# A change to a kernel

A Trainium2 kernel in Tile for eight cores. Each change is traced through the code before it is run; then its result is given, and at the end why.

## The inputs

From the reference program:

~~~python
kernel_name = 'mk_recurrent_d1_jaxref_r8_dbb3de'
_drawn_inputs = setup_float32
def setup_float32(seed: int=0):
    np.random.seed(seed)
    _w = jnp.asarray
    def _L0_attn_setup():
        import jax, jax.numpy as jnp
        import numpy as np
        D_MODEL, NUM_HEADS, D_HEAD, SEQ, BATCH = (128, 16, 64, 512, 1)
        key = jax.random.key(0)
        ks = jax.random.split(key, 5)
        scale = 1.0 / np.sqrt(D_MODEL)
        x = jax.random.normal(ks[0], (BATCH, SEQ, D_MODEL), dtype=jnp.float32)
        W_K = jax.random.normal(ks[1], (NUM_HEADS, D_HEAD, D_MODEL), dtype=jnp.float32) * scale
        W_Q = jax.random.normal(ks[2], (NUM_HEADS, D_HEAD, D_MODEL), dtype=jnp.float32) * scale
        W_V = jax.random.normal(ks[3], (NUM_HEADS, D_HEAD, D_MODEL), dtype=jnp.float32) * scale
        W_O = jax.random.normal(ks[4], (D_MODEL, NUM_HEADS * D_HEAD), dtype=jnp.float32) * scale
        return {'x': x, 'W_K': W_K, 'W_Q': W_Q, 'W_V': W_V, 'W_O': W_O}
    _L0_attn_in = _L0_attn_setup()
    def _L0_ffn_setup():
        import jax, jax.numpy as jnp
        import numpy as np
        HIDDEN = 128
        INTER = 512
        key = jax.random.key(0)
        k1, k2, k3, k4, k5 = jax.random.split(key, 5)
        hidden_states = jax.random.normal(k1, (4, 256, HIDDEN), dtype=jnp.float32)
        W1 = jax.random.normal(k2, (HIDDEN, INTER), dtype=jnp.float32) * (1.0 / np.sqrt(HIDDEN))
        b1 = jax.random.normal(k3, (INTER,), dtype=jnp.float32) * 0.02
        W2 = jax.random.normal(k4, (INTER, HIDDEN), dtype=jnp.float32) * (1.0 / np.sqrt(INTER))
        b2 = jax.random.normal(k5, (HIDDEN,), dtype=jnp.float32) * 0.02
        return {'hidden_states': hidden_states, 'W1': W1, 'b1': b1, 'W2': W2, 'b2': b2}
    _L0_ffn_in = _L0_ffn_setup()
    _d = {'L0_attn_x': _L0_attn_in['x'], 'L0_attn_W_K': _L0_attn_in['W_K'], 'L0_attn_W_Q': _L0_attn_in['W_Q'], 'L0_attn_W_V': _L0_attn_in['W_V'], 'L0_attn_W_O': _L0_attn_in['W_O'], 'L0_ffn_W1': _L0_ffn_in['W1'], 'L0_ffn_b1': _L0_ffn_in['b1'], 'L0_ffn_W2': _L0_ffn_in['W2'], 'L0_ffn_b2': _L0_ffn_in['b2']}
    _x0 = _d['L0_attn_x']
    _d['L0_attn_x'] = jax.random.normal(jax.random.fold_in(jax.random.key(0), 1), (4, 1024, 128), dtype=_x0.dtype)
    del _x0
    return _d
def setup_float32(seed=0):
    import zlib
    import numpy as np
    out = dict(_drawn_inputs(seed))
    spreads = {}
    factors = {'L0_ffn_b1': 8.0, 'L0_ffn_b2': 8.0}
    for name, (base, spread) in spreads.items():
        noise = np.random.default_rng([zlib.crc32(name.encode()), seed]).standard_normal(out[name].shape)
        drawn = base * np.exp(spread * noise) if base else spread * noise
        out[name] = jnp.asarray(drawn.astype(out[name].dtype))
    for name, factor in factors.items():
        out[name] = (out[name] * factor).astype(out[name].dtype)
    return out
def setup_inputs():
    return {k: jnp.asarray(v).astype(jnp.bfloat16) for k, v in setup_float32(0).items()}
~~~

## The kernel

This version passes the check below.

~~~python
import concourse.bass as bass
from concourse import mybir
from concourse.masks import make_identity
BF = mybir.dt.bfloat16
F32 = mybir.dt.float32
ACTF = mybir.ActivationFunctionType
ALU = mybir.AluOpType
ET = mybir.EngineType
def input_shard_spec():
    return {
        "L0_attn_x": (("core_a", "core_b"), None, None),
        "L0_attn_W_K": ("hbm", None, None),
        "L0_attn_W_Q": ("hbm", None, None),
        "L0_attn_W_V": ("hbm", None, None),
        "L0_attn_W_O": (None, "hbm"),
    }
def kernel(tc, ins, outs):
    nc = tc.nc
    x, out = ins["L0_attn_x"], outs[0]
    psum = bass.MemoryType.PSUM
    with (
        tc.tile_pool(name="const", bufs=1) as cp,
        tc.tile_pool(name="work", bufs=2) as wp,
        tc.tile_pool(name="pt", bufs=14) as ptp,
        tc.tile_pool(name="ps_s", bufs=3, space=psum) as ps_s,
        tc.tile_pool(name="ps_z", bufs=1, space=psum) as ps_z,
        tc.tile_pool(name="ps_m", bufs=1, space=psum) as ps_m,
        tc.manual_schedule(engines={ET.PE, ET.Activation, ET.DVE}),
    ):
        xs = cp.tile([128, 4, 2, 128], BF, name="xs")
        xv = x[0].rearrange("(j p t) d -> p j t d", p=128, t=2)
        wq = cp.tile([128, 4, 128], BF, name="wq")
        wk = cp.tile([128, 4, 128], BF, name="wk")
        wv = cp.tile([128, 4, 128], BF, name="wv")
        wo = cp.tile([128, 4, 128], BF, name="wo")
        w1 = cp.tile([128, 4, 128], BF, name="w1")
        w2 = cp.tile([128, 4, 128], BF, name="w2")
        b1 = cp.tile([128, 4], BF, name="b1")
        b2 = cp.tile([128, 128], BF, name="b2")
        def wview(name):
            return ins[name][:, :, :].rearrange("n h d -> (n h) d").rearrange("(c p) d -> p c d", p=128)
        wkv, wqv, wvv = wview("L0_attn_W_K"), wview("L0_attn_W_Q"), wview("L0_attn_W_V")
        nc.sync.dma_start(out=xs[:, 0], in_=xv[:, 0])
        nc.sync.dma_start(out=wk[:, 0], in_=wkv[:, 0])
        nc.sync.dma_start(out=wq[:, 0], in_=wqv[:, 0])
        nc.sync.dma_start(out=xs[:, 1], in_=xv[:, 1])
        nc.sync.dma_start(out=wv[:, 0], in_=wvv[:, 0])
        nc.sync.dma_start(out=xs[:, 2], in_=xv[:, 2])
        nc.sync.dma_start(out=xs[:, 3], in_=xv[:, 3])
        for w, v in ((wk, wkv), (wq, wqv), (wv, wvv)):
            nc.sync.dma_start(out=w[:, 1:4], in_=v[:, 1:4])
        nc.sync.dma_start(out=w1[:], in_=ins["L0_ffn_W1"][:, :].rearrange("h (c i) -> h c i", c=4))
        with nc.allow_non_contiguous_dma("small bias loads"):
            nc.sync.dma_start(out=b1[:], in_=ins["L0_ffn_b1"][:].rearrange("(c i) -> i c", c=4))
            nc.sync.dma_start(out=b2[:], in_=ins["L0_ffn_b2"][:].partition_broadcast(128))
        nc.sync.dma_start(out=w2[:], in_=ins["L0_ffn_W2"][:, :].rearrange("(c i) h -> i c h", c=4))
        nc.sync.dma_start(out=wo[:], in_=ins["L0_attn_W_O"][:, :].rearrange("d (c f) -> d c f", c=4))
        nc.scalar.preload_act_table_set("exp_and_others")
        wz = cp.tile([128, 512], BF, name="wz")
        nc.vector.memset(wz[:], 0.0)
        ident = cp.tile([128, 128], BF, name="ident")
        make_identity(nc, ident[:])
        va = cp.tile([128, 8, 8, 65], BF, name="va")
        nc.gpsimd.memset(va[:, :, :, 64:65], 1.0)
        mv = cp.tile([128, 4, 2, 2], F32, name="mv")
        vpe = cp.tile([128, 4, 2], F32, name="vpe")
        cst = cp.tile([128, 2, 4, 2], F32, name="cst")
        nc.gpsimd.memset(cst[:, 0], 1e-5)
        nc.gpsimd.memset(cst[:, 1], -0.5)
        rstd = cp.tile([128, 4, 2], F32, name="rstd")
        xn = cp.tile([128, 4, 2, 128], BF, name="xn")
        xh = cp.tile([128, 4, 2, 128], F32, name="xh")
        def ln_stat(j):
            sts = []
            for t in range(2):
                st = wp.tile([128, 6], F32, name="st", bufs=8)
                nc.vector.bn_stats(out=st[:], in_=xs[:, j, t])
                sts.append(st)
            for t in range(2):
                nc.vector.bn_aggr(out=mv[:, j, t], in_=sts[t][:])
        def ln_rstd(a, b):
            nc.gpsimd.tensor_tensor(out=vpe[:, a:b], in0=mv[:, a:b, :, 1], in1=cst[:, 0, a:b], op=ALU.add)
            nc.gpsimd.tensor_tensor(out=rstd[:, a:b], in0=vpe[:, a:b], in1=cst[:, 1, a:b], op=ALU.pow)
        def ln_norm(j, eng):
            for t in range(2):
                eng.tensor_scalar(
                    out=xn[:, j, t], in0=xs[:, j, t], scalar1=mv[:, j, t, 0:1], scalar2=rstd[:, j, t : t + 1],
                    op0=ALU.subtract, op1=ALU.mult,
                )
        wkT = cp.tile([128, 4, 128], BF, name="wkT")
        wqT = cp.tile([128, 4, 128], BF, name="wqT")
        wvT = cp.tile([128, 4, 128], BF, name="wvT")
        woT = cp.tile([128, 4, 128], BF, name="woT")
        def evict(engine, dst, src):
            if engine == "act":
                nc.scalar.copy(dst, src)
            else:
                nc.vector.tensor_copy(dst, src)
        def wtrans(jobs):
            n = sum(b - a for _, _, a, b, _, _ in jobs)
            p = ps_s.tile([128, n, 128], BF, name="wtp", tag="s")
            o = 0
            for src, dst, a, b, scale, engine in jobs:
                for c in range(a, b):
                    nc.tensor.transpose(p[:, o + c - a], src[:, c], ident[:])
                if engine == "act":
                    nc.scalar.activation(dst[:, a:b], p[:, o : o + b - a], ACTF.Copy, scale=scale)
                else:
                    nc.vector.tensor_scalar(
                        out=dst[:, a:b], in0=p[:, o : o + b - a], scalar1=scale, scalar2=None, op0=ALU.mult
                    )
                o += b - a
        xnT = cp.tile([128, 1024], BF, name="xnT")
        kq = cp.tile([128, 4, 2, 1024], BF, name="kq")
        def xtrans(jj):
            p = ps_m.tile([128, 2, 128], BF, name="xtp", tag="m")
            for t in range(2):
                nc.tensor.transpose(p[:, t], xn[:, jj, t], ident[:])
            nc.vector.tensor_copy(
                xnT[:, jj * 256 : jj * 256 + 256].rearrange("d (p t) -> d t p", t=2), p[:]
            )
        def kq0(jj, e1, e2):
            p = ps_s.tile([128, 2, 256], F32, name="kq0p", tag="s")
            cols = slice(jj * 256, jj * 256 + 256)
            for k, w in enumerate((wkT, wqT)):
                nc.tensor.matmul(p[:, k], w[:, 0], xnT[:, cols], start=(k == 0), stop=(k == 1), skip_group_check=True)
            if e1 == e2:
                evict(e1, kq[:, 0, :, cols], p[:])
            else:
                evict(e1, kq[:, 0, 0, cols], p[:, 0])
                evict(e2, kq[:, 0, 1, cols], p[:, 1])
        def v0(jj, engine):
            p = ps_m.tile([128, 2, 128], F32, name="v0p", tag="m")
            for t in range(2):
                kt = 2 * jj + t
                nc.tensor.matmul(
                    p[:, t], xnT[:, kt * 128 : kt * 128 + 128], wvT[:, 0],
                    start=(t == 0), stop=(t == 1), skip_group_check=True,
                )
            evict(engine, va[:, 2 * jj : 2 * jj + 2, 0:2, 0:64], p[:].rearrange("p t (h e) -> p t h e", h=2))
        def kqproj(c, half, engine="dve"):
            p = ps_s.tile([128, 2, 512], F32, name="kqp", tag="s")
            cols = slice(half * 512, half * 512 + 512)
            for k, w in enumerate((wkT, wqT)):
                nc.tensor.matmul(p[:, k], w[:, c], xnT[:, cols], start=True, stop=True)
            evict(engine, kq[:, c, :, cols], p[:])
        def vproj(c, engine="dve"):
            p = ps_s.tile([128, 8, 128], F32, name="vp", tag="s")
            for kt in range(8):
                nc.tensor.matmul(
                    p[:, kt], xnT[:, kt * 128 : kt * 128 + 128], wvT[:, c],
                    start=(kt % 4 == 0), stop=(kt % 4 == 3), skip_group_check=True,
                )
            evict(engine, va[:, :, 2 * c : 2 * c + 2, 0:64], p[:].rearrange("p k (h e) -> p k h e", h=2))
        hT = cp.tile([128, 4, 1024], BF, name="hT")
        g = cp.tile([128, 4, 2, 128], F32, name="g")
        def ffn_h(jj):
            p = ps_s.tile([128, 4, 256], F32, name="hp", tag="s")
            cols = slice(jj * 256, jj * 256 + 256)
            for k in range(4):
                nc.tensor.matmul(p[:, k], w1[:, k], xnT[:, cols], start=(k % 2 == 0), stop=(k % 2 == 1), skip_group_check=True)
            for k in range(4):
                nc.vector.tensor_scalar(
                    out=hT[:, k, cols], in0=p[:, k], scalar1=b1[:, k : k + 1], scalar2=0.0,
                    op0=ALU.add, op1=ALU.max,
                )
        def ffn_y(jj):
            p = ps_m.tile([128, 2, 128], F32, name="yp", tag="m")
            for t in range(2):
                for k in range(4):
                    hv = hT[:, k, jj * 256 : jj * 256 + 256].rearrange("i (p t) -> i t p", t=2)
                    nc.tensor.matmul(p[:, t], hv[:, t], w2[:, k], start=(k == 0), stop=(k == 3))
            y = wp.tile([128, 2, 128], F32, name="y")
            nc.vector.tensor_tensor(out=y[:], in0=p[:], in1=b2[:].unsqueeze(1).to_broadcast([128, 2, 128]), op=ALU.add)
            th = wp.tile([128, 2, 128], F32, name="th")
            nc.scalar.activation(th[:], y[:], ACTF.Tanh, scale=0.5)
            yt = wp.tile([128, 2, 128], F32, name="yt")
            nc.gpsimd.tensor_tensor(out=yt[:], in0=th[:], in1=y[:], op=ALU.mult)
            nc.gpsimd.tensor_tensor(out=g[:, jj], in0=yt[:], in1=y[:], op=ALU.add)
        units = []
        for c in range(3):
            for jj in range(4):
                units.append((jj, c, [2 * jj, 2 * jj + 1], True))
                for k in range(0, 2 * jj, 2):
                    units.append((jj, c, [k, k + 1], False))
        for jj in range(4):
            units.append((jj, 3, [2 * jj, 2 * jj + 1], True))
        for jj in range(4):
            for k in range(0, 2 * jj, 2):
                units.append((jj, 3, [k, k + 1], False))
        n = len(units)
        avseq = []
        for c in range(4):
            for jj in range(4):
                grp = [u for u in range(n) if units[u][0] == jj and units[u][1] == c]
                grp = grp[1:] + grp[:1] if c < 3 else grp
                for i, u in enumerate(grp):
                    avseq.append((u, i == 0, i == len(grp) - 1))
        pts = {}
        def scores(u):
            jj, c, kts, diag = units[u]
            p = ps_s.tile([128, 2, 512], F32, name="sp", tag="s")
            for i, kt in enumerate(kts):
                q0 = 128 if (diag and i == 1) else 0
                w = 256 - q0
                for hh in range(2):
                    rows = slice(hh * 64, hh * 64 + 64)
                    nc.tensor.matmul(
                        p[:, hh, i * 256 : i * 256 + w],
                        kq[rows, c, 0, kt * 128 : kt * 128 + 128],
                        kq[rows, c, 1, jj * 256 + q0 : jj * 256 + 256],
                        start=(i == 0), stop=(i == 1), skip_group_check=True,
                    )
            pt = ptp.tile([128, 2, 512], BF, name="pt")
            w = 384 if diag else 512
            nc.scalar.activation(pt[:, :, 0:w], p[:, :, 0:w], ACTF.Exp, scale=0.125)
            if diag:
                v = pt[:].rearrange("p h (s q) -> p h s q", s=2)[:, :, :, 0:128]
                nc.gpsimd.affine_select(
                    out=v, in_=v, pattern=[[0, 2], [0, 2], [1, 128]], compare_op=ALU.is_ge, fill=0.0,
                    base=0, channel_multiplier=-1,
                )
            pts[u] = pt
        cur = {}
        rden = cp.tile([128, 4, 4, 2, 2], F32, name="rden")
        zsb = {}
        ztb = {}
        def av(u, first, last):
            jj, c, kts, diag = units[u]
            if first:
                cur["z"] = ps_z.tile([128, 2, 2, 65], F32, name="zp", tag="z")
            z = cur["z"]
            pt = pts.pop(u)
            st = first
            for i, kt in enumerate(kts):
                for hh in range(2):
                    for t in range(2):
                        if diag and i == 1:
                            if t == 0:
                                continue
                            lhs = pt[:, hh, 256:384]
                        else:
                            lhs = pt[:, hh, i * 256 + t * 128 : i * 256 + t * 128 + 128]
                        nc.tensor.matmul(
                            z[:, t, hh], lhs, va[:, kt, 2 * c + hh], start=st, stop=last and i == 1,
                            skip_group_check=True,
                        )
                        st = False
            if last:
                if jj == 0:
                    zsb[c] = wp.tile([128, 4, 2, 2, 64], BF, name="zs")
                r = rden[:, c, jj]
                nc.vector.reciprocal(r, z[:, :, :, 64])
                nc.vector.tensor_tensor(
                    out=zsb[c][:, jj], in0=z[:, :, :, 0:64], in1=r.unsqueeze(3).to_broadcast([128, 2, 2, 64]), op=ALU.mult
                )
        def ztrans(c, a, b):
            if a == 0:
                ztb[c] = cp.tile([128, 4, 256], BF, name=f"zt{c}")
            p = ps_m.tile([128, b - a, 2, 128], BF, name="ztp", tag="m")
            for jj in range(a, b):
                for t in range(2):
                    nc.tensor.transpose(p[:, jj - a, t], zsb[c][:, jj, t].rearrange("p h e -> p (h e)"), ident[:])
            nc.vector.tensor_copy(ztb[c][:, a:b], p[:].rearrange("p j t q -> p j (t q)"))
        def outproj(jj):
            last = jj == 3
            p = ps_m.tile([128, 2, 128], F32, name="op", tag="m")
            for t in range(2):
                for c in range(4):
                    zv = ztb[c][:, jj].rearrange("f (p t) -> f t p", t=2)
                    nc.tensor.matmul(p[:, t], zv[:, t], woT[:, c], start=(c == 0), stop=(c == 3))
            sg = wp.tile([128, 2, 128], F32, name="sg")
            nc.vector.tensor_tensor(out=sg[:], in0=p[:], in1=g[:, jj], op=ALU.mult)
            mine = wp.tile([128, 256], BF, name="mine", bufs=4)
            (nc.vector if last else nc.gpsimd).tensor_tensor(
                out=mine[:].rearrange("p (t d) -> p t d", t=2), in0=sg[:], in1=xh[:, jj], op=ALU.add
            )
            every = wp.tile([128, 8, 256], BF, name="every", bufs=4)
            with tc.collective(replica_groups=[list(range(8))], shared_outs=[every[:]], sems=1) as cc:
                (recv,) = cc.sems
                inc = cc.remote_dma_broadcast_einops(every[:], mine[:], remote_sem=recv, repeat="R p f -> S p R f")
                cc.wait_inc(recv, inc, acquire=[every[:]])
            ob = wp.tile([128, 4, 256], BF, name="ob", bufs=4)
            ev = every[:].rearrange("p (b h) f -> p b h f", h=2)
            ov = out[:, jj * 256 : jj * 256 + 256, :].rearrange("b (p t) d -> p b (t d)", t=2)
            hs = (slice(0, 2), slice(2, 4)) if last else (slice(0, 4),)
            for h in hs:
                (nc.vector if last else nc.gpsimd).tensor_tensor(out=ob[:, h], in0=ev[:, h, 0], in1=ev[:, h, 1], op=ALU.add)
                nc.sync.dma_start(out=ov[:, h], in_=ob[:, h])
        warm = ps_s.tile([128, 512], F32, name="warm", tag="s")
        for _ in range(8):
            nc.tensor.matmul(warm[:], wz[:, 0:128], wz[:], start=True, stop=True)
        ln_stat(0)
        ln_rstd(0, 1)
        ln_norm(0, nc.vector)
        wtrans([(wk, wkT, 0, 1, 1.0, "act"), (wq, wqT, 0, 1, 1.0, "act")])
        xtrans(0)
        ln_stat(1)
        ln_rstd(1, 2)
        kq0(0, "dve", "act")
        ln_norm(1, nc.gpsimd)
        ln_stat(2)
        ln_stat(3)
        ln_rstd(2, 4)
        ln_norm(2, nc.gpsimd)
        ln_norm(3, nc.gpsimd)
        nc.gpsimd.tensor_scalar(out=xh[:], in0=xs[:], scalar1=0.5, scalar2=0.0, op0=ALU.mult, op1=ALU.add)
        pre = {
            0: [lambda: xtrans(1), lambda: wtrans([(wv, wvT, 0, 1, 1.0, "dve")]), lambda: kq0(1, "act", "dve")],
        }
        fill = {
            0: [
                lambda: v0(0, "act"), lambda: xtrans(2), lambda: kq0(2, "act", "dve"),
                lambda: v0(1, "dve"), lambda: xtrans(3), lambda: kq0(3, "act", "dve"),
                lambda: v0(2, "dve"), lambda: wtrans([(wk, wkT, 1, 4, 1.0, "dve"), (wq, wqT, 1, 4, 1.0, "dve")]),
                lambda: v0(3, "dve"), lambda: kqproj(1, 0),
                lambda: wtrans([(wv, wvT, 1, 4, 1.0, "dve"), (wo, woT, 0, 4, 0.5, "dve")]), lambda: kqproj(1, 1),
            ],
            1: [lambda: vproj(1), lambda: ffn_h(0), lambda: kqproj(2, 0), lambda: ffn_h(1), lambda: kqproj(2, 1), lambda: ffn_y(0), lambda: vproj(2), lambda: ffn_y(1)],
            2: [lambda: ffn_h(2), lambda: kqproj(3, 0), lambda: ffn_h(3), lambda: kqproj(3, 1), lambda: ffn_y(2), lambda: vproj(3), lambda: ffn_y(3)],
            3: [],
        }
        sched = {
            0: 3, 1: 3, 2: 2, 3: 2, 4: 2, 5: 2, 6: 2, 7: 2, 8: 1, 9: 1,
        }
        nvis = n // 2
        ai = 0
        zq = []
        for v in range(nvis + 1):
            c = min(v // 5, 3)
            if v < nvis:
                scores(2 * v)
                if v == 0:
                    for f in pre[0]:
                        f()
                scores(2 * v + 1)
            left = 5 - v % 5
            k = sched.get(v, -(-len(fill[c]) // left))
            todo, fill[c] = fill[c][:k], fill[c][k:]
            q, zq = zq, []
            if todo:
                todo.pop(0)()
            while ai < n and avseq[ai][0] < 2 * v:
                u, first, last = avseq[ai]
                av(u, first, last)
                ai += 1
                if todo:
                    todo.pop(0)()
                if last:
                    zq.append(units[u][:2])
            for f in todo:
                f()
            for jj, c in q:
                if c < 3:
                    if jj == 3:
                        ztrans(c, 0, 4)
                else:
                    ztrans(c, jj, jj + 1)
                    outproj(jj)
        for jj, c in zq:
            ztrans(c, jj, jj + 1)
            outproj(jj)
~~~

## The check

Each version is built for the chip and then run in the instruction-level simulator with its race detector on. The run must end, and the outputs must be finite and agree with the reference within bounds. A version can fail by a data race, a semaphore race, a deadlock, NaN or inf, wrong values, a read of memory that it has not written, or a refusal by the build. The simulator fills memory that was never written with NaN and refuses most reads of bytes that still belong to an earlier tile. Tile gives a tile its slot at its first write; tiles of one tag take their slots in the order in which the code first writes them, while other ready work may be reordered; a deadlock over slots is found when the kernel is built.

## Change 1, to the kernel above

~~~diff
--- before.py
+++ after.py
@@ -1,3 +1,4 @@
+import contextlib
 import concourse.bass as bass
 from concourse import mybir
 from concourse.masks import make_identity
@@ -19,14 +20,19 @@
     x, out = ins["L0_attn_x"], outs[0]
     psum = bass.MemoryType.PSUM
     with (
+        contextlib.ExitStack() as ctx,
         tc.tile_pool(name="const", bufs=1) as cp,
         tc.tile_pool(name="work", bufs=2) as wp,
         tc.tile_pool(name="pt", bufs=14) as ptp,
         tc.tile_pool(name="ps_s", bufs=3, space=psum) as ps_s,
         tc.tile_pool(name="ps_z", bufs=1, space=psum) as ps_z,
         tc.tile_pool(name="ps_m", bufs=1, space=psum) as ps_m,
-        tc.manual_schedule(engines={ET.PE, ET.Activation, ET.DVE}),
+        tc.manual_schedule(engines={ET.PE, ET.Activation, ET.DVE, ET.Pool}),
     ):
+        every = [cp.tile([128, 8, 256], BF, name=f"every{jj}") for jj in range(4)]
+        cc = ctx.enter_context(
+            tc.collective(replica_groups=[list(range(8))], shared_outs=[e[:] for e in every], sems=4)
+        )
         xs = cp.tile([128, 4, 2, 128], BF, name="xs")
         xv = x[0].rearrange("(j p t) d -> p j t d", p=128, t=2)
         wq = cp.tile([128, 4, 128], BF, name="wq")
@@ -55,7 +61,8 @@
             nc.sync.dma_start(out=b2[:], in_=ins["L0_ffn_b2"][:].partition_broadcast(128))
         nc.sync.dma_start(out=w2[:], in_=ins["L0_ffn_W2"][:, :].rearrange("(c i) h -> i c h", c=4))
         nc.sync.dma_start(out=wo[:], in_=ins["L0_attn_W_O"][:, :].rearrange("d (c f) -> d c f", c=4))
-        nc.scalar.preload_act_table_set("exp_and_others")
+        eps = cp.tile([128, 1], F32, name="eps")
+        nc.vector.memset(eps[:], 1e-5)
         wz = cp.tile([128, 512], BF, name="wz")
         nc.vector.memset(wz[:], 0.0)
         ident = cp.tile([128, 128], BF, name="ident")
@@ -81,6 +88,10 @@
         def ln_rstd(a, b):
             nc.gpsimd.tensor_tensor(out=vpe[:, a:b], in0=mv[:, a:b, :, 1], in1=cst[:, 0, a:b], op=ALU.add)
             nc.gpsimd.tensor_tensor(out=rstd[:, a:b], in0=vpe[:, a:b], in1=cst[:, 1, a:b], op=ALU.pow)
+        def ln_rstd0():
+            nc.scalar.activation(vpe[:, 0:1], mv[:, 0:1, :, 1], ACTF.Sqrt, bias=eps[:])
+            nc.scalar.preload_act_table_set("exp_and_others")
+            nc.vector.reciprocal(rstd[:, 0:1], vpe[:, 0:1])
         def ln_norm(j, eng):
             for t in range(2):
                 eng.tensor_scalar(
@@ -262,8 +273,8 @@
                 for t in range(2):
                     nc.tensor.transpose(p[:, jj - a, t], zsb[c][:, jj, t].rearrange("p h e -> p (h e)"), ident[:])
             nc.vector.tensor_copy(ztb[c][:, a:b], p[:].rearrange("p j t q -> p j (t q)"))
+        sems = list(cc.sems)
         def outproj(jj):
-            last = jj == 3
             p = ps_m.tile([128, 2, 128], F32, name="op", tag="m")
             for t in range(2):
                 for c in range(4):
@@ -272,84 +283,92 @@
             sg = wp.tile([128, 2, 128], F32, name="sg")
             nc.vector.tensor_tensor(out=sg[:], in0=p[:], in1=g[:, jj], op=ALU.mult)
             mine = wp.tile([128, 256], BF, name="mine", bufs=4)
-            (nc.vector if last else nc.gpsimd).tensor_tensor(
+            nc.vector.tensor_tensor(
                 out=mine[:].rearrange("p (t d) -> p t d", t=2), in0=sg[:], in1=xh[:, jj], op=ALU.add
             )
-            every = wp.tile([128, 8, 256], BF, name="every", bufs=4)
-            with tc.collective(replica_groups=[list(range(8))], shared_outs=[every[:]], sems=1) as cc:
-                (recv,) = cc.sems
-                inc = cc.remote_dma_broadcast_einops(every[:], mine[:], remote_sem=recv, repeat="R p f -> S p R f")
-                cc.wait_inc(recv, inc, acquire=[every[:]])
+            inc = cc.remote_dma_broadcast_einops(every[jj][:], mine[:], remote_sem=sems[jj], repeat="R p f -> S p R f")
+            cc.wait_inc(sems[jj], inc, acquire=[every[jj][:]])
+        def finish(jj):
             ob = wp.tile([128, 4, 256], BF, name="ob", bufs=4)
-            ev = every[:].rearrange("p (b h) f -> p b h f", h=2)
+            ev = every[jj][:].rearrange("p (b h) f -> p b h f", h=2)
             ov = out[:, jj * 256 : jj * 256 + 256, :].rearrange("b (p t) d -> p b (t d)", t=2)
-            hs = (slice(0, 2), slice(2, 4)) if last else (slice(0, 4),)
-            for h in hs:
-                (nc.vector if last else nc.gpsimd).tensor_tensor(out=ob[:, h], in0=ev[:, h, 0], in1=ev[:, h, 1], op=ALU.add)
+            for h in ((slice(0, 2), slice(2, 4)) if jj == 3 else (slice(0, 4),)):
+                nc.vector.tensor_tensor(out=ob[:, h], in0=ev[:, h, 0], in1=ev[:, h, 1], op=ALU.add)
                 nc.sync.dma_start(out=ov[:, h], in_=ob[:, h])
-        warm = ps_s.tile([128, 512], F32, name="warm", tag="s")
-        for _ in range(8):
-            nc.tensor.matmul(warm[:], wz[:, 0:128], wz[:], start=True, stop=True)
+        warm = ps_z.tile([128, 512], F32, name="warm", tag="z")
+        def dummy(k):
+            for _ in range(k):
+                nc.tensor.matmul(warm[:], wz[:, 0:128], wz[:], start=True, stop=True)
+        dummy(8)
         ln_stat(0)
-        ln_rstd(0, 1)
+        ln_rstd0()
+        ln_stat(1)
+        wtrans([(wk, wkT, 0, 1, 1.0, "act"), (wq, wqT, 0, 1, 1.0, "act")])
         ln_norm(0, nc.vector)
-        wtrans([(wk, wkT, 0, 1, 1.0, "act"), (wq, wqT, 0, 1, 1.0, "act")])
+        ln_rstd(1, 2)
+        dummy(1)
         xtrans(0)
-        ln_stat(1)
-        ln_rstd(1, 2)
+        dummy(1)
+        ln_norm(1, nc.vector)
         kq0(0, "dve", "act")
-        ln_norm(1, nc.gpsimd)
         ln_stat(2)
+        xtrans(1)
+        scores(0)
         ln_stat(3)
         ln_rstd(2, 4)
-        ln_norm(2, nc.gpsimd)
+        ln_norm(2, nc.vector)
         ln_norm(3, nc.gpsimd)
+        wtrans([(wv, wvT, 0, 1, 1.0, "dve")])
+        kq0(1, "act", "act")
+        v0(0, "dve")
+        xtrans(2)
+        scores(1)
+        scores(2)
         nc.gpsimd.tensor_scalar(out=xh[:], in0=xs[:], scalar1=0.5, scalar2=0.0, op0=ALU.mult, op1=ALU.add)
-        pre = {
-            0: [lambda: xtrans(1), lambda: wtrans([(wv, wvT, 0, 1, 1.0, "dve")]), lambda: kq0(1, "act", "dve")],
-        }
-        fill = {
-            0: [
-                lambda: v0(0, "act"), lambda: xtrans(2), lambda: kq0(2, "act", "dve"),
-                lambda: v0(1, "dve"), lambda: xtrans(3), lambda: kq0(3, "act", "dve"),
-                lambda: v0(2, "dve"), lambda: wtrans([(wk, wkT, 1, 4, 1.0, "dve"), (wq, wqT, 1, 4, 1.0, "dve")]),
-                lambda: v0(3, "dve"), lambda: kqproj(1, 0),
-                lambda: wtrans([(wv, wvT, 1, 4, 1.0, "dve"), (wo, woT, 0, 4, 0.5, "dve")]), lambda: kqproj(1, 1),
-            ],
-            1: [lambda: vproj(1), lambda: ffn_h(0), lambda: kqproj(2, 0), lambda: ffn_h(1), lambda: kqproj(2, 1), lambda: ffn_y(0), lambda: vproj(2), lambda: ffn_y(1)],
-            2: [lambda: ffn_h(2), lambda: kqproj(3, 0), lambda: ffn_h(3), lambda: kqproj(3, 1), lambda: ffn_y(2), lambda: vproj(3), lambda: ffn_y(3)],
-            3: [],
-        }
-        sched = {
-            0: 3, 1: 3, 2: 2, 3: 2, 4: 2, 5: 2, 6: 2, 7: 2, 8: 1, 9: 1,
-        }
-        nvis = n // 2
-        ai = 0
         zq = []
-        for v in range(nvis + 1):
-            c = min(v // 5, 3)
-            if v < nvis:
-                scores(2 * v)
-                if v == 0:
-                    for f in pre[0]:
-                        f()
-                scores(2 * v + 1)
-            left = 5 - v % 5
-            k = sched.get(v, -(-len(fill[c]) // left))
-            todo, fill[c] = fill[c][:k], fill[c][k:]
-            q, zq = zq, []
+        state = {"a": 0}
+        def avs(lim):
+            while state["a"] < n and avseq[state["a"]][0] < lim:
+                u, first, last = avseq[state["a"]]
+                av(u, first, last)
+                state["a"] += 1
+                if last:
+                    zq.append(units[u][:2])
+                yield
+        W = [
+            [lambda: kq0(2, "dve", "dve"), lambda: v0(1, "dve"), lambda: xtrans(3)],
+            [lambda: kq0(3, "dve", "dve"), lambda: v0(2, "dve"), lambda: wtrans([(wk, wkT, 1, 4, 1.0, "dve"), (wq, wqT, 1, 4, 1.0, "dve")])],
+            [lambda: v0(3, "dve"), lambda: kqproj(1, 0)],
+            [lambda: wtrans([(wv, wvT, 1, 4, 1.0, "dve"), (wo, woT, 0, 4, 0.5, "dve")]), lambda: kqproj(1, 1)],
+            [lambda: vproj(1), lambda: ffn_h(0)],
+            [lambda: kqproj(2, 0), lambda: ffn_y(0)],
+            [lambda: ffn_h(1), lambda: kqproj(2, 1)],
+            [lambda: ffn_y(1), lambda: vproj(2)],
+            [lambda: ffn_h(2)],
+            [lambda: kqproj(3, 0), lambda: ffn_y(2)],
+            [lambda: ffn_h(3), lambda: kqproj(3, 1)],
+            [lambda: ffn_y(3), lambda: vproj(3)],
+        ]
+        nxt = 3
+        fin = []
+        while nxt < n or state["a"] < n:
+            todo = W.pop(0) if W else []
+            lim = nxt
+            for _ in range(2):
+                if nxt < n:
+                    scores(nxt)
+                    nxt += 1
+            q, zq[:] = list(zq), []
             if todo:
                 todo.pop(0)()
-            while ai < n and avseq[ai][0] < 2 * v:
-                u, first, last = avseq[ai]
-                av(u, first, last)
-                ai += 1
+            for _ in avs(lim):
                 if todo:
                     todo.pop(0)()
-                if last:
-                    zq.append(units[u][:2])
             for f in todo:
                 f()
+            for f in fin:
+                finish(f)
+            fin = []
             for jj, c in q:
                 if c < 3:
                     if jj == 3:
@@ -357,6 +376,10 @@
                 else:
                     ztrans(c, jj, jj + 1)
                     outproj(jj)
+                    fin.append(jj)
         for jj, c in zq:
             ztrans(c, jj, jj + 1)
             outproj(jj)
+            fin.append(jj)
+        for f in fin:
+            finish(f)
~~~

### Trace

1. The diff, in order.
   - Imports `contextlib`, opens an `ExitStack`, and adds `ET.Pool` to the manually ordered engines.
   - `every` moves from pool `work` (`bufs=4`) to four tiles in `const`. One collective with `sems=4` replaces four with `sems=1`.
   - The early table preload becomes an `eps` tile plus a memset. `ln_rstd0` adds a Sqrt on ScalarE, then the preload, then a VectorE reciprocal.
   - `outproj` puts `mine` on VectorE always and ends at `wait_inc`. `finish` holds the add and the output DMA.
   - `warm` moves from `ps_s` tag "s" to `ps_z` tag "z". `dummy` issues 8+1+1 matmuls.
   - The start order changes: `scores(0)`, `scores(1)` and `scores(2)` are now traced before the loop.
   - `pre`, `fill` and `sched` are replaced by `W`, `nxt`, `lim` and `fin`.

2. Space. Each `every` is 8·256·2 = 4096 bytes per partition, and four of them are 16 KiB both before and after. `eps` adds a small padded slot. In PSUM, `ps_s` is 3 × 4 KiB = 6 banks, and `ps_z` and `ps_m` are one each. `warm` is 512·4 = 2048 bytes, one bank, so the total stays at 8.

3. `warm` in `ps_z`. Does a later dummy meet a `zp`? The last `dummy(1)` stands before `ln_norm(1, nc.vector)`. The first `zp` is written by `av` inside the loop, after it in PE order. Nothing reads `warm`. Closed by the position of `dummy`.

4. First rstd. `eps` is memset before use, by VectorE. `mv[:, 0:1, :, 1]` is written by `ln_stat(0)` before `ln_rstd0()`. ScalarE writes `vpe[:, 0:1]`, and the reciprocal writes `rstd[:, 0:1]`. The bias is a [128,1] fp32 operand, which ACTIVATE accepts. The value is 1/sqrt(var + 1e-5), the same as the old power of −0.5. Sqrt needs another table set than exp. The Trainium skill's ScalarE page says a pass of the compiler back end puts a load before every activation that needs one, and the explicit preload of the exp set follows the Sqrt. Closed.

5. `ln_rstd(1, 2)` and `ln_rstd(2, 4)` stay on Pool and read `mv` after `ln_stat(1)` and after `ln_stat(2)`/`ln_stat(3)`. They use `cst`, memset earlier. `ln_norm(2, nc.vector)` follows `ln_rstd(2, 4)`. Every input is written first.

6. Transposed inputs before the loop. `xtrans(0)` follows `ln_norm(0)`, `xtrans(1)` follows `ln_norm(1)`, and `xtrans(2)` follows `ln_norm(2)`. `kq0(0, ...)` writes `kq[:, 0, :, 0:256]` and `kq0(1, ...)` writes `kq[:, 0, :, 256:512]`. These are the only writers of `kq` before the loop. `wvT[:, 0]` is written by its `wtrans` before `v0(0, "dve")`.

7. Unit numbers, by hand for c = 0:
   - jj=0 gives u0 with kts [0,1].
   - jj=1 gives u1 [2,3] and u2 [0,1].
   - jj=2 gives u3 [4,5], u4 [0,1] and u5 [2,3].
   - jj=3 gives u6 [6,7], then u7, u8 and u9.
   - c=1 begins at u10, c=2 at u20 and c=3 at u30, so n = 40.

8. Early scores. `scores(0)` reads K and Q columns 0:256, written by `kq0(0)`. `scores(1)` reads K 256:512 and Q 256:512, and `scores(2)` reads K 0:256 and Q 256:512. All are written by `kq0(0)` and `kq0(1)`. Closed.

9. First loop trip. `nxt = 3`, and `todo = W.pop(0)` is `[kq0(2), v0(1), xtrans(3)]`, not yet called. `lim = 3`. Then `for _ in range(2)` calls `scores(3)` and `scores(4)`. Only afterwards does `todo.pop(0)()` call `kq0(2, "dve", "dve")`. Does `scores(3)` need what `kq0(2)` writes?
   - `scores(3)` has jj=2, c=0, kts [4,5]. It reads `kq[rows, c, 0, kt * 128 : kt * 128 + 128]`, columns 512:640 and 640:768, and Q columns `jj * 256 + q0 : jj * 256 + 256`, within 512:768.
   - The writer of columns 512:768 at c=0 is `evict(e1, kq[:, 0, :, cols], p[:])` of `kq0(2)`.
   - That call is traced after the read. `kq` has one `const` tile, and `kqproj` writes only c=1..3, so no other line fills those bytes.

10. Could Tile reorder the pair so that the write comes first? The read is traced first, so the later write stands behind it as a write-after-read. PE is also among the manually ordered engines: the score matmuls precede the `kq0(2)` matmuls on PE. The eviction depends on those `kq0(2)` matmuls, so it cannot land before the score matmuls on any schedule.

11. Compare with the old loop, to test the indexing. It called `scores(2v)` and `scores(2v+1)`. At v=0 these were u0 and u1, followed by three fills ending in `kq0(2)`; u3 came at v=1. The second trip's fills ended in `kq0(3)`, and u6 came at v=3. The old order therefore kept each producer ahead. The new loop starts from 3 instead of 0, yet still places `kq0(2)` behind the trip's scores.

12. Second trip. `scores(5)` has jj=2, so its bytes are written by then. `scores(6)` has jj=3 and needs columns 768:1024, written by `kq0(3)`, which is the first item of W[1] and again comes after the scores. It is the same fault a second time.
    - Trip 3 takes u7 and u8, after `kq0(3)`.
    - Trip 4 (index 3) takes u9 and u10. u10 is c=1, jj=0 and needs `kqproj(1, 0)`, in W[2], which is done.
    - Trip 5 takes u11 and u12. Trip 6 takes u13, with jj=2 and columns 512:768, after `kqproj(1, 1)` in W[3].
    - c=2 begins with u20 in trip index 8 (u19, u20), after W[5] and W[6]. c=3 begins with u30 in index 13, after W[10].
    - Only jj=2 and jj=3 of c=0 are too early.

13. Slots. A `pt` is held from `scores` until its `av`, which runs once its unit is below `lim`. Some units are reordered behind their group, and for c=3 the diagonals u30–u33 wait for the units after them. That is about ten live tiles, below 14. Each `ps_s` and `ps_m` tile is consumed inside its own function. No cycle shows.

14. Collective. Each jj uses its own `sems[jj]`, and `finish(jj)` comes after the `wait_inc` that acquires `every[jj]`. `fin` is emptied one trip later and again at the end, so all four output blocks are stored. `ctx` is entered first and so exits last, after the pools. What its exit does is not printed, so nothing rests on it.

15. Effect of step 9. `kq` columns 512:768 at c=0 hold bytes that nothing has written. The Exp of those scores goes into `pt` u3 and on into `z`. The first event is the matmul's read of unwritten SBUF.

16. Weighing. The read by `scores(3)` before `kq0(2)` is certain on every schedule. The read by `scores(6)` before `kq0(3)` is the same and comes later. The other places closed, apart from the unseen collective exit. The forecast is a read of never-written memory.

Verdict before the run: it reads memory that it has not written, or goes out of bounds (chance of passing: 3 in 100).

### Result

The version read memory that it had not written, or went out of bounds.

~~~text
concourse.bass_interp.WorkerFailure: Worker process crashed during simulation: 1 (exit code 1), 2 (exit code 1), 3 (exit code 1), 4 (exit code 1), 5 (exit code 1), 6 (exit code 1), 7 (exit code 1), 8 (exit code 1)
Worker 1 raised RuntimeError: Attempt to read data for sbuf tensor kq_169 (id: 34) accessed memory that's uninitialized
(The other workers' errors are in this exception's `raised`, and on stderr.)
~~~

## Trying a fix

Steps 9 and 12 found this fault. The message's `kq_169` is the tile `kq`: on trip one `scores(3)` reads its columns 512:768 before `kq0(2)` writes them, and trip two repeats this with `scores(6)` and `kq0(3)`. Popping `todo` before the scores cures both.

~~~diff
--- before.py
+++ after.py
@@ -355,4 +355,6 @@
             todo = W.pop(0) if W else []
             lim = nxt
+            if todo:
+                todo.pop(0)()
             for _ in range(2):
                 if nxt < n:
@@ -360,6 +362,4 @@
                     nxt += 1
             q, zq[:] = list(zq), []
-            if todo:
-                todo.pop(0)()
             for _ in avs(lim):
                 if todo:
~~~

`kq0(2)` and `kq0(3)` now precede `scores(3)` and `scores(6)`, and `xtrans(2)` and `xtrans(3)` already precede them. No item of `W` depends on its own trip's scores; later projections keep their margin. PSUM stays at 8 banks, and the `pt` count is unchanged. The main remaining risk is a second fault hidden by the first: the collective entered through `ctx` exits after the pools, which the printed code does not settle. Chance of passing: 77 in 100.

The patched version passed the check.

The run confirms that each producer now precedes its scores; the collective's exit raised nothing in the simulator, and the version was not run on a chip. The patch cures the fault and keeps the change. It gives up issuing scores first on all twelve trips that take work from `W`, though only two needed it. Calling `kq0(2)` after `xtrans(2)`, and `kq0(3)` after `xtrans(3)` in the first entry of `W`, should also do; no run tested that.

## Why change 1 failed

The deciding rule is the one in step 10: a read traced before its producer has nothing to wait for, and Tile holds the later write behind it. Before the change, u3 came at v=1, after `kq0(2)` at v=0, and u6 came at v=3, after `kq0(3)` at v=1.

A chip would be harmed too: by the code, its matmuls would take whatever those SBUF bytes held, and wrong scores would follow.

The trace in hindsight. Step 9 decided it, with step 10 closing off reordering.

Step 13 is false twice. "About ten live tiles": the loop by hand peaks at five, for example u3, u5, u6, u7, u8 on the trip with `lim` 7. "The diagonals u30–u33 wait for the units after them": u30 and u31 wait for no later unit, u32 is consumed after u34, and u33 after u36. The finding that 14 slots suffice stands.

The second fault, in step 12, is absent from the patched version. Step 14 left the unprinted exit of the collective open; the pass settles it for the simulator only.

To carry over. When a change moves the first units of a software-pipelined loop ahead of it, list the columns that the moved units and the consumers of each remaining trip read, and check that each producer is traced before its readers, not later in the same trip.
